# A change to a kernel

A Trainium2 kernel in raw Bass for eight cores. Each change is traced through the code before it is run; then its result is given, and at the end why.

## The inputs

From the reference program:

~~~python
kernel_name = 'mk_macaron_d1_jaxref_4096_70c49c'
~~~

The reference program's inputs, by name, type and shape, before any split over the cores:

~~~text
L0_attn_x: float32 [2, 4096, 4096]
L0_attn_Wq: float32 [4096, 4096]
L0_attn_Wk: float32 [128, 4096]
L0_attn_Wv: float32 [128, 4096]
L0_attn_Wo: float32 [4096, 4096]
L0_ffn_W_base: float32 [4096, 4096]
L0_ffn_b_base: float32 [4096]
L0_ffn_W_router: float32 [8, 4096]
L0_ffn_A: float32 [8, 16, 4096]
L0_ffn_B: float32 [8, 4096, 16]
~~~

## The kernel

This version passes the check below. Parts that the changes do not touch are left out, as marked.

~~~python
import numpy as np
import concourse.bass as bass
import concourse.mybir as mybir
from concourse.bass_utils import run_bass_kernel_spmd
from contextlib import ExitStack
F32 = mybir.dt.float32
BF16 = mybir.dt.bfloat16
AX = mybir.AxisListType
ALU = mybir.AluOpType
ACT = mybir.ActivationFunctionType
D = 4096
NC = 32
H = 32
DH = 128
OWN = 1024
EXT = 1536
NKC = EXT // 128
SCALE = 1.0 / float(np.sqrt(128.0))
EPS = 1e-5
AW = 56784
def resh(ap, shape):
    names = [chr(97 + i) for i in range(len(shape))]
    return ap.rearrange("p (" + " ".join(names) + ") -> p " + " ".join(names),
                        **{n: s for n, s in zip(names, shape)})
class Region:
    def __init__(self, t, off, words):
        self.t, self.off, self.end = t, off, off + words
    def f32(self, words, shape=None):
        o = self.off
        self.off += words
        assert self.off <= self.end, (self.off, self.end)
        ap = self.t[:, o:o + words]
        return resh(ap, shape) if shape else ap
    def bf16(self, n, shape=None):
        ap = self.f32((n + 1) // 2).bitcast(BF16)
        return resh(ap, shape) if shape else ap
    def sub(self, words):
        o = self.off
        self.off += words
        assert self.off <= self.end, (self.off, self.end)
        return Region(self.t, o, words)
    def again(self):
        return Region(self.t, self.off, self.end - self.off)
def program(T):
    nc = bass.Bass("TRN2", target_bir_lowering=False, dynamic_dma_scratch_size=2048)
    dt = lambda n, s, d=F32, k="ExternalInput": nc.dram_tensor(n, s, d, kind=k).ap()
# ... lines 47 to 66 left out
    E = ctx.enter_context
    arena = E(nc.sbuf_tensor("arena", [128, AW], F32))
    PS = E(nc.psum_tensor("PS", [128, 4096], F32))
    bank = lambda b: PS[:, b * 512:(b + 1) * 512]
    bankh = lambda b: PS[:, b * 512:(b + 1) * 512].bitcast(BF16)
    tk = lambda t: slice(t * 512, (t + 1) * 512)
    root = Region(arena, 0, AW)
    cst = root.sub(1488)
    XCR = [root.sub(8192) for _ in range(3)]
    OR = root.sub(16384)
    WR = [root.sub(2048) for _ in range(3)]
    SGR = root.sub(4096)
    KVR = root.sub(4096)
# ... lines 80 to 91 left out
    vmb = cst.bf16(NKC)
    a01 = cst.f32(16)
    eyef = cst.f32(128)
    rst = cst.f32(NC * 8)
# ... lines 96 to 128 left out
    sqr = o1.sub(1024)
    f1["sqs"] = [sqr.again().f32(1024)[:, k * 512:(k + 1) * 512] for k in range(2)]
    vTb = [sqr.bf16(512) for _ in range(2)]
    OT = OR.again().bf16(2 * H * 512, (2, H, 512))
    x1r = XCR[1].again()
    f2 = dict(ar=x1r.bf16(NC * 136, (NC, 136)), bb=x1r.bf16(D),
              xs=[x1r.f32(512) for _ in range(4)], tmp=[x1r.f32(512) for _ in range(2)],
              hw=x1r.bf16(OWN))
    kv2 = KVR.again()
    f2.update(acc1=kv2.f32(1024), acc2=kv2.f32(1024), sqs=[kv2.f32(512) for _ in range(2)],
              rh=kv2.f32(1024))
    FF = {"f1": f1, "wo": f2, "f2": f2}
    kvr = KVR.again()
    krb = kvr.bf16(EXT)
    vext = kvr.bf16(NKC * 130, (NKC, 130))
    tab = [[kvr.f32(512) for _ in range(2)] for _ in range(2)]
    tab = {0: tab[0], 1: tab[1], 2: tabh}
    att = XCR[2].again()
    sgb = [att.bf16(3072) for _ in range(2)]
    rt1 = [att.f32(512) for _ in range(2)]
    rt2 = [att.f32(512) for _ in range(2)]
    qrb = [att.bf16(512) for _ in range(2)]
    utm = [att.f32(128) for _ in range(4)]
    obf = [att.bf16(128) for _ in range(8)]
    usm = [att.f32(8) for _ in range(2)]
    x2v = XCR[2].again().f32(8192)
    xbuf = [KVR.again().f32(4096), x2v[:, 0:4096], x2v[:, 4096:8192], SGR.again().f32(4096)]
    up0 = XCR[0].again().f32(8192)
    x2s = [up0[:, 4096 + k * 1024:4096 + (k + 1) * 1024] for k in range(4)]
    x2s += [x2v[:, k * 1024:(k + 1) * 1024] for k in range(8)]
    upo = OR.again().f32(8192)
    x2s += [upo[:, k * 1024:(k + 1) * 1024] for k in range(8)]
    xc3 = [xc[0], xc[2]]
    NAMES = ["cst", "setup", "cast", "rcopy", "pcopy", "hwcopy", "acczero",
             "moments", "sqrt", "normed", "turned", "mturn", "dmul", "hwt", "evac", "acc",
             "mlow", "mrcol", "mhwt", "mk", "mout", "mstat",
             "sq", "meanback", "varback", "ln", "rs1", "tables", "kvhalf", "krope", "vmul", "vdone",
             "mkv", "mvt", "c1v", "c1p", "mq", "rope", "qadd", "msc", "sig", "mav", "comb", "mtr", "ocopy",
             "c2v", "c2p"]
    NAMES += ["stg%d" % k for k in range(2)] + ["xa%d" % k for k in range(4)] + ["xb%d" % k for k in range(4)]
    NAMES += ["xs%d" % k for k in range(4)] + ["st%d" % k for k in range(4)]
    NAMES += ["rg%d" % k for k in range(8)] + ["ry%d" % k for k in range(20)] + ["cs%d" % k for k in range(2)]
    S = {n: E(nc.semaphore("s_" + n)) for n in NAMES}
    C = {n: 0 for n in NAMES}
    def up(name, key, by=1):
        C[name] += by
        T[name, key] = C[name]
        return S[name], by
    def at(name, key):
        return S[name], T.get((name, key), 1)
    TK, TV, TQ, TO, TF = 32, 33, 34, 66, 98
    halves = [(0, 0), (0, 1), (1, 0), (1, 1), ("wa", 0), ("wa", 1), (2, 0), (2, 1), ("bs", 0), ("bs", 1)]
    halves += [(k, hf) for k in range(3, TO + 7) for hf in range(2)] + [("wa2", 0), ("wa2", 1)]
    halves += [(TO + 7, 0), (TO + 7, 1), ("bs2", 0), ("bs2", 1)]
    halves += [(k, hf) for k in range(TO + 8, TF + 32) for hf in range(2)]
    HALF = {key: m for m, key in enumerate(halves)}
    def half_src(key):
        k, hf = key
        cols = slice(hf * 2048, (hf + 1) * 2048)
        if k in ("wa", "wa2"):
            return wa_h[:, cols]
        if k in ("bs", "bs2"):
# ... lines 191 to 202 left out
    def half_dst(key):
        k, hf = key
        ch = slice(hf * 16, (hf + 1) * 16)
        if k == "wa":
            return f1["ar"][:, ch, 0:128]
        if k == "wa2":
            return f2["ar"][:, ch, 0:128]
        if k == "bs":
            return resh(f1["bb"], (NC, 128))[:, ch, :]
        if k == "bs2":
            return resh(f2["bb"], (NC, 128))[:, ch, :]
        return wring[k % 3][:, ch, :]
    order1 = [(of, t) for t in range(3) for of in range(3)]
# ... lines 216 to 222 left out
    EV = [("f1",) + p for p in order1] + [("wo",) + p for p in ordero] + [("f2",) + p for p in order2]
    EN = {key: n for n, key in enumerate(EV)}
    MM = [("f1",) + p for p in order1] + [("wo",) + p for p in ordero] + [("f2",) + p for p in prods2]
    MN = {key: n for n, key in enumerate(MM)}
    def bank_of(key):
        base = {"f1": 0, "wo": 96, "f2": 96}[key[0]]
        return (MN[key] - base) % 4
    def before_in_bank(key):
        n = MN[key] - 4
        return MM[n] if n >= 0 and (key[0] != "wo" or n >= 96) else None
    tile_last = {}
    for of in range(32):
        tile_last[of] = ("mk", ("f1", of, 2 if of < 29 else 1))
        tile_last[TO + of] = ("mout", ("wo", of, 1))
        tile_last[TF + of] = ("mk", ("f2", of, 1))
    tile_last[TK] = ("mkv", (1, 0))
    tile_last[TV] = ("mkv", (1, 1))
    for h in range(H):
        tile_last[TQ + h] = ("mq", 2 * h + 1)
    xslot = [0, 1, 2, 0, 1, 2, 0, 1, 2, 0, 3, 0]
    x1_seq = [(t, c) for t in (2, 0, 1) for c in range(0, NC, 2)]
    x1_slot = [n % 8 if n < 32 else n % 4 for n in range(48)]
    x1_after, nx = [], 8
    for n in range(48):
        x1_after.append([])
        while nx < 48 and nx - (8 if nx < 36 else 4) <= n:
            x1_after[n].append(nx)
            nx += 1
    x1_of = {}
    for n, (t, c) in enumerate(x1_seq):
        x1_of[(t, c)] = x1_of[(t, c + 1)] = n
    c1 = lambda n: "c1p" if n % 4 == 3 else "c1v"
    MB = {2: (6, 4), 0: (7, 5), 1: (6, 4)}
    x2_seq = [(t, c) for t in range(2) for c in range(0, NC, 2)]
    x2_slot = [n if n < 12 else 12 + (n - 12) % 8 for n in range(32)]
    x2_after, nx = [], 20
    for n in range(32):
        x2_after.append([])
        while nx < 32 and nx - 8 <= n:
            x2_after[n].append(nx)
            nx += 1
    x2_of = {}
    for n, (t, c) in enumerate(x2_seq):
        x2_of[(t, c)] = x2_of[(t, c + 1)] = n
    c2 = lambda n: "c2p" if n % 4 == 3 else "c2v"
    MB2 = {0: (6, 4), 1: (7, 5)}
    NU = 2 * H
    SC_AT = [13, 15, 18, 23, 26, 29]
    SB = [(2,), (3,), (4,), (5,), (0, 1), (6, 7)]
    AV_AT = {0: 0, 4: 1, 16: 2, 21: 3}
    kv_bank = {2: (0, 1), 0: (2, 3), 1: (4, 5)}
    def ext_slot(e):
        return 8 + e if e < 2 else (e - 2 if e < 10 else e)
    def s_col(j, p):
        if 2 <= j <= 5:
            return (j - 2) * 512 + p * 128
        if j < 2:
            return 2048 + j * 256 + p * 128
        return 2560 + (j - 6) * 256 + (p - 2) * 128
    def sc_bank(u, k):
        return 2 + (6 * u + k) % 3
    def sync(sy):
        sy.dma_start(out=eyef, in_=eye_h).then_inc(*up("cst", 0, 16))
        sy.dma_start(out=bh, in_=bb_h).then_inc(*up("cst", 1, 16))
        sy.dma_start(out=vmf, in_=vm_h).then_inc(*up("cst", 2, 16))
        sy.dma_start(out=a01, in_=a01_h).then_inc(*up("cst", 3, 16))
        sy.dma_start(out=rst, in_=wr_h).then_inc(*up("cst", 4, 16))
        def half(*key):
            m = HALF[key]
            if m >= 2:
                sy.wait_ge(*at("cast", m - 2))
            if m in (10, 11):
                sy.wait_ge(*at("normed", 10))
            sy.dma_start(out=stg[m % 2], in_=half_src(key)).then_inc(*up("stg%d" % (m % 2), m, 16))
        def tile(k):
            half(k, 0)
            half(k, 1)
        def piece(i):
            k = xslot[i]
            if i == 10:
                sy.wait_ge(*at("cast", HALF[("bs", 1)]))
            earlier = [j for j in range(i) if xslot[j] == k]
            if earlier:
                sy.wait_ge(*at("normed", earlier[-1]))
            sy.dma_start(out=xbuf[k][:, 0:2048], in_=xp_h[i][:, 0:2048]).then_inc(*up("xa%d" % k, i, 16))
            sy.dma_start(out=xbuf[k][:, 2048:4096], in_=xp_h[i][:, 2048:4096]).then_inc(*up("xb%d" % k, i, 16))
        def residual(n):
# ... lines 310 to 312 left out
            k = n % 4
            if stage == "wo" and n - 96 < 4:
                sy.wait_ge(*at("mq", NU - 1))
            elif n >= 4:
                sy.wait_ge(*at("st%d" % k, n - 4))
# ... lines 318 to 327 left out
        def x1_load(n):
# ... lines 329 to 336 left out
            if n < 8:
                sy.wait_ge(*at("hwcopy", ("f1", 2)))
                sy.wait_ge(*at("mturn", (10, 3)))
                sy.wait_ge(*at("normed", 11))
            sy.dma_start(out=resh(ring4[k], (2, 512)), in_=x1h[t, c:c + 2].rearrange("c p n -> p c n")
                         ).then_inc(*up("rg%d" % k, n, 16))
        def x1_loads_behind(first, count):
            for n in range(first, first + count):
                for m in x1_after[n]:
                    x1_load(m)
# ... lines 347 to 380 left out
        def residual1(n):
            if n < 96:
                residual(n)
# ... lines 384 to 399 left out
        def table(t, j, earlier):
            sy.wait_ge(*at("mk", ("f1", 31, 1)))
            if earlier is not None:
                sy.wait_ge(*at("tables", (earlier, 1)))
            sy.dma_start(out=csr[2 * j], in_=cos_h[t]).then_inc(*up("cs%d" % j, (t, 0), 16))
            sy.dma_start(out=csr[2 * j + 1], in_=sin_h[t]).then_inc(*up("cs%d" % j, (t, 1), 16))
# ... lines 406 to 420 left out
        def x2_load(n):
# ... lines 422 to 428 left out
            if n < 12:
                sy.wait_ge(*at("mtr", NU - 1))
                sy.wait_ge(*at("ocopy", NU - 1))
                sy.wait_ge(*at("comb", (NU - 1, 3)))
                sy.wait_ge(*at("qadd", NU - 1))
                sy.wait_ge(*at("mq", NU - 1))
            else:
                sy.wait_ge(*at("mout", ("wo", 31, 0)))
            sy.dma_start(out=resh(x2s[k], (2, 512)), in_=x2h[t, c:c + 2].rearrange("c p n -> p c n")
                         ).then_inc(*up("ry%d" % k, n, 16))
        def x2_loads_behind(first, count):
            for n in range(first, first + count):
                for m in x2_after[n]:
                    x2_load(m)
        def residualo(n):
            if n < 160:
                residual(n)
# ... lines 446 to 495 left out
        for of in range(3, 32):
            if of > 3 and of + 3 < 32:
                tile(TF + of + 3)
            for t in range(2):
# ... lines 500 to 504 left out
    def gpsimd(q):
# ... lines 506 to 508 left out
        def store(stage, of, t, sums=True):
            n = EN[stage, of, t]
            f = FF[stage]
            xs = f["xs"][n % 4]
            dst = {"f1": x1h, "wo": x2h, "f2": out_h}[stage]
            q.wait_ge(*at("evac", n))
            q.dma_start(out=dst[t, of], in_=xs).then_inc(*up("st%d" % (n % 4), n, 16))
            if sums:
                a1 = f["acc1"][:, tk(t)]
                a2 = f["acc2"][:, tk(t)]
                if (stage, t) in last_sum:
                    q.wait_ge(*at("acc", ("a2", last_sum[stage, t])))
                q.tensor_tensor(a1, a1, xs, ALU.add).then_inc(*up("acc", ("a1", n)))
                q.wait_ge(*at("sq", n))
                q.tensor_tensor(a2, a2, f["sqs"][n % 2], ALU.add).then_inc(*up("acc", ("a2", n)))
                last_sum[stage, t] = n
        for t in range(3):
# ... lines 526 to 530 left out
        def center1(first, count):
            for n in range(first, first + count):
                if n % 4 == 3:
                    t, c = x1_seq[n]
                    q.wait_ge(*at("rg%d" % x1_slot[n], n))
                    q.wait_ge(*at("meanback", ("f1", t)))
                    q.wait_ge(*at("mk", ("f1", 31, t)))
                    q.tensor_tensor(xc[t][:, c:c + 2, :], resh(ring4[x1_slot[n]], (2, 512)),
                                    f1["acc1"][:, tk(t)].unsqueeze(1).broadcast_to([128, 2, 512]),
                                    ALU.subtract).then_inc(*up("c1p", n))
        store("f1", 29, 2, False)
        store("f1", 30, 2, False)
        store("f1", 31, 2, False)
        center1(0, 2)
        store("f1", 29, 0, False)
        center1(2, 5)
        store("f1", 30, 0, False)
        center1(7, 5)
        store("f1", 31, 0, False)
        center1(12, 4)
        store("f1", 29, 1, False)
        center1(16, 5)
        store("f1", 30, 1, False)
        center1(21, 5)
        store("f1", 31, 1, False)
        center1(26, 22)
        for u in range(NU):
            q.wait_ge(*at("rope", u))
            if u >= 2:
                q.wait_ge(*at("sig", (u - 2, 5)))
            q.tensor_tensor(qrb[u % 2], rt1[u % 2], rt2[u % 2], ALU.add).then_inc(*up("qadd", u))
        q.wait_ge(*at("acczero", "wo"))
        q.drain()
        store("wo", 0, 0)
        store("wo", 0, 1)
        for of in range(1, 29):
            for t in range(2):
                store("wo", of, t)
        def center2(first, count):
            for n in range(first, first + count):
                if n % 4 == 3:
                    t, c = x2_seq[n]
                    q.wait_ge(*at("ry%d" % x2_slot[n], n))
                    q.wait_ge(*at("meanback", ("wo", t)))
                    if n >= 8:
                        q.wait_ge(*at("c2v", 2))
                        q.wait_ge(*at("c2p", 3))
                    if n >= 16:
                        q.wait_ge(*at("c2v", 10))
                        q.wait_ge(*at("c2p", 11))
                    q.tensor_tensor(xc3[t][:, c:c + 2, :], resh(x2s[x2_slot[n]], (2, 512)),
                                    f2["acc1"][:, tk(t)].unsqueeze(1).broadcast_to([128, 2, 512]),
                                    ALU.subtract).then_inc(*up("c2p", n))
# ... lines 584 to 597 left out
    def scalar(a):
        def cast(*key, parts=1, behind=None):
            m = HALF[key]
            k, hf = key
            if behind is not None:
                a.wait_ge(*behind)
            a.wait_ge(*at("stg%d" % (m % 2), m))
            if not isinstance(k, str) and k >= 3 and hf == 0:
                a.wait_ge(*at(*tile_last[k - 3]))
            src, dst = resh(stg[m % 2], (16, 128)), half_dst(key)
            n = 16 // parts
            for j in range(parts - 1):
                a.activation(dst[:, j * n:(j + 1) * n, :], src[:, j * n:(j + 1) * n, :], ACT.Copy)
            a.activation(dst[:, 16 - n:16, :], src[:, 16 - n:16, :], ACT.Copy).then_inc(*up("cast", m))
        def tile(k, parts=1):
            cast(k, 0, parts=parts)
            cast(k, 1, parts=parts)
        def deviation(i):
            a.wait_ge(*at("moments", i))
            a.activation(std[i % 2], meanvar[i % 2][:, 1:2], ACT.Sqrt, bias=eps4, scale=4.0).then_inc(*up("sqrt", i))
        def turned(i):
            t, p = i // 4, i % 4
            for g in range(4):
                a.wait_ge(*at("mturn", (i, g)))
                a.activation(xc[t][:, 8 * g:8 * g + 8, p * 128:(p + 1) * 128],
                             resh(bankh(6 + g % 2)[:, 0:1024], (8, 128)), ACT.Copy).then_inc(*up("turned", (i, g)))
        def gate(stage, t):
            if stage == "f2":
                a.wait_ge(*at("mrcol", t))
                if t > 0:
                    a.wait_ge(*at("hwt", (stage, t - 1)))
                a.activation(rcol, bank(6)[:, 0:4], ACT.Copy).then_inc(*up("rcopy", t))
            a.wait_ge(*at("dmul", (stage, t)))
            a.activation(p1, dm, ACT.Sigmoid, scale=2.0)
            a.activation(p2, dm, ACT.Sigmoid, scale=-2.0).then_inc(*up("pcopy", (stage, t)))
        def hwcopy(stage, t):
            a.wait_ge(*at("mhwt", (stage, t)))
            a.activation(FF[stage]["hw"][:, tk(t)], bankh(4)[:, 0:512], ACT.Copy).then_inc(*up("hwcopy", (stage, t)))
        def sq(stage, of, t):
            n = EN[stage, of, t]
            f = FF[stage]
            a.wait_ge(*at("evac", n))
            if stage == "wo" and n - 96 < 2:
                a.wait_ge(*at("acczero", "wo"))
            elif n >= 2:
                a.wait_ge(*at("acc", ("a2", n - 2)))
            a.activation(f["sqs"][n % 2], f["xs"][n % 4], ACT.Square).then_inc(*up("sq", n))
        def late(stage, of, t):
            n = EN[stage, of, t]
            f = FF[stage]
            s = f["sqs"][n % 2].bitcast(BF16)
            a.wait_ge(*at("evac", n))
            ps, po, pt = EV[n - 2]
            if po < 29:
                a.wait_ge(*at("acc", ("a2", n - 2)))
            else:
                a.wait_ge(*at("mstat", (ps, pt, po - 29)))
            a.activation(s[:, 0:512], f["xs"][n % 4], ACT.Copy)
            a.activation(s[:, 512:1024], f["xs"][n % 4], ACT.Square).then_inc(*up("sq", n))
        def stat(stage, t, mb):
            f = FF[stage]
            a.wait_ge(*at("mstat", (stage, t, 2)))
            a.activation(f["acc1"][:, tk(t)], bank(mb), ACT.Copy)
            a.activation(f["acc2"][:, tk(t)], bank(mb), ACT.Square).then_inc(*up("meanback", (stage, t)))
        for i in range(3):
            deviation(i)
# ... lines 664 to 669 left out
        a.wait_ge(*at("cst", 4))
        a.activation(f1["ar"][:, :, 128:136], resh(rst, (NC, 8)), ACT.Copy)
        cast("wa", 0)
        cast("wa", 1)
# ... lines 674 to 716 left out
        def rs1(t):
            a2 = f1["acc2"][:, tk(t)]
            a.wait_ge(*at("varback", ("f1", t)))
            a.activation(a2, a2, ACT.Ln, bias=eps1, scale=1.0).then_inc(*up("ln", ("f1", t)))
            a.wait_ge(*at("ln", ("f1", t)))
            a.activation(a2, a2, ACT.Exp, scale=-0.5).then_inc(*up("rs1", t))
        stat("f1", 1, 6)
        rs1(2)
        rs1(0)
        tile(TQ + 1)
        rs1(1)
        def ocopy(u):
            a.wait_ge(*at("mtr", u))
            if u == 0:
                a.wait_ge(*at("vdone", 1))
                for of, t in ((31, 0), (31, 2), (31, 1), (30, 1), (29, 1)):
                    n = EN["f1", of, t]
                    a.wait_ge(*at("st%d" % (n % 4), n))
                a.wait_ge(*at("c1p", 47))
            a.activation(OT[:, u % 2, u // 2, :], bankh(7)[:, 0:512], ACT.Copy).then_inc(*up("ocopy", u))
        def sigmoid(u, k):
            a.wait_ge(*at("msc", (u, k)))
            if u >= 2:
                a.wait_ge(*at("mav", (u - 2, 3)))
            a.activation(sgb[u % 2][:, k * 512:(k + 1) * 512], bank(sc_bank(u, k)), ACT.Sigmoid,
                         scale=SCALE).then_inc(*up("sig", (u, k)))
        for u in range(NU):
            if u < NU - 1:
                cast(TQ + 2 + u // 2, u % 2, parts=2)
            else:
                cast(TO + 1, 1, parts=2)
            if u >= 2:
                ocopy(u - 2)
            for k in range(6):
                sigmoid(u, k)
        tile(TO + 2)
        ocopy(NU - 2)
        ocopy(NU - 1)
        sq("wo", 0, 0)
        for of in range(1, 29):
            if of > 1:
                tile(TO + of + 2)
            if of == 4:
                a.wait_ge(*at("mq", NU - 1))
                a.activation(f2["ar"][:, :, 128:136], resh(rst, (NC, 8)), ACT.Copy)
            for t in range(2):
                if of == 1 and t == 0:
                    tile(TO + 3)
                    sq("wo", 0, 1)
                sq("wo", of, t)
                if of in (4, 5) and t == 0:
                    name = "wa2" if of == 4 else "bs2"
                    cast(name, 0)
                    cast(name, 1)
# ... lines 771 to 781 left out
        def rs2(t):
            rh = f2["rh"][:, tk(t)]
            a.wait_ge(*at("varback", ("wo", t)))
            a.activation(rh, f2["acc2"][:, tk(t)], ACT.Ln, bias=eps4, scale=4.0).then_inc(*up("ln", ("wo", t)))
            a.wait_ge(*at("ln", ("wo", t)))
            a.activation(rh, rh, ACT.Exp, scale=-0.5).then_inc(*up("rs1", ("wo", t)))
# ... lines 788 to 801 left out
    def vector(v):
# ... lines 803 to 810 left out
        v.drain()
        v.tensor_scalar(bh, bh, 0.5, None, ALU.mult)
        v.memset(f1["acc1"], 0.0)
        v.memset(f1["acc2"], 0.0).then_inc(*up("acczero", "f1"))
        def normalise(i):
# ... lines 816 to 830 left out
            v.tensor_scalar(xnt[j], x, meanvar[j][:, 0:1], rstd[j], ALU.subtract,
                            ALU.mult).then_inc(*up("normed", i))
        arv = resh(PS[:, 4 * 512:6 * 512], (4, 256))
        b8 = lambda x: x.unsqueeze(2).broadcast_to([128, 4, 8])
        def gating(stage, t):
# ... lines 836 to 849 left out
            else:
                v.tensor_tensor(dm, m1, m2, ALU.subtract)
                v.drain()
                v.wait_ge(*at("rcopy", t))
                v.tensor_tensor(dm, dm, rcol, ALU.mult).then_inc(*up("dmul", (stage, t)))
            v.wait_ge(*at("pcopy", (stage, t)))
            v.scalar_tensor_tensor(eq1, eq1, 2.0, b8(p1), ALU.mult, ALU.mult)
# ... lines 857 to 861 left out
            if (stage, t) != ("f1", 0):
                v.wait_ge(*at("mhwt", (stage, t - 1) if t > 0 else ("f1", 2)))
            for p in range(3):
                v.tensor_tensor(h4[:, p], resh(arv[:, p, 0:128], (8, 16)),
                                eq1[:, p, :].unsqueeze(2).broadcast_to([128, 8, 16]), ALU.mult)
            v.tensor_tensor(h4[:, 3], resh(arv[:, 3, 0:128], (8, 16)),
                            eq1[:, 3, :].unsqueeze(2).broadcast_to([128, 8, 16]),
                            ALU.mult).then_inc(*up("hwt", (stage, t)))
        def evac(stage, of, t):
            key = (stage, of, t)
# ... lines 872 to 877 left out
            if stage == "wo":
                v.tensor_tensor(xs, b, xs, ALU.add).then_inc(*up("evac", n))
            elif stage == "f1":
                v.scalar_tensor_tensor(xs, b, bh[:, of:of + 1], xs, ALU.add, ALU.add).then_inc(*up("evac", n))
            else:
                if of == 0:
                    v.wait_ge(*at("rs1", ("wo", t)))
                v.tensor_tensor(b, b, f["rh"][:, tk(t)], ALU.mult)
                v.drain()
                v.scalar_tensor_tensor(xs, b, bh[:, of:of + 1], xs, ALU.add, ALU.add).then_inc(*up("evac", n))
        def varback(stage, t, sb):
            a2 = FF[stage]["acc2"][:, tk(t)]
            v.wait_ge(*at("meanback", (stage, t)))
            v.tensor_tensor(a2, bank(sb), a2, ALU.subtract).then_inc(*up("varback", (stage, t)))
        for i in range(4):
            normalise(i)
# ... lines 894 to 909 left out
        def center1(first, count):
            for n in range(first, first + count):
                if n % 4 != 3:
                    t, c = x1_seq[n]
                    v.wait_ge(*at("rg%d" % x1_slot[n], n))
                    if n % 16 == 0:
                        v.wait_ge(*at("meanback", ("f1", t)))
                        v.wait_ge(*at("mk", ("f1", 31, t)))
                    v.tensor_tensor(xc[t][:, c:c + 2, :], resh(ring4[x1_slot[n]], (2, 512)),
                                    bank(MB[t][0]).unsqueeze(1).broadcast_to([128, 2, 512]),
                                    ALU.subtract).then_inc(*up("c1v", n))
        evac("f1", 29, 2)
        evac("f1", 30, 2)
# ... lines 923 to 936 left out
        evac("f1", 31, 1)
        def tables(t, j):
            a2 = f1["acc2"][:, tk(t)]
            v.wait_ge(*at("cs%d" % j, (t, 1)))
            v.wait_ge(*at("rs1", t))
            v.tensor_tensor(tab[t][0], csr[2 * j], a2, ALU.mult)
            v.tensor_tensor(tab[t][1], csr[2 * j + 1], a2, ALU.mult).then_inc(*up("tables", (t, 1)))
            v.drain()
        def rotate(src, tb, r1, r2):
            v.tensor_tensor(r1, src, tb[0], ALU.mult)
            v.tensor_tensor(r2[0:64], src[64:128], tb[1][0:64], ALU.mult)
            return v.tensor_tensor(r2[64:128], src[0:64], tb[1][64:128], ALU.mult)
        def keys(t):
            v.wait_ge(*at("mkv", (t, 0)))
            if t == 2:
                v.wait_ge(*at("c1v", 30))
                v.wait_ge(*at("c1p", 31))
            rotate(bank(kv_bank[t][0]), tab[t], f1["tmp"][0], f1["tmp"][1]).then_inc(*up("kvhalf", (t, 0)))
            v.drain()
            v.tensor_tensor(krb[:, tk(t)], f1["tmp"][0], f1["tmp"][1], ALU.add).then_inc(*up("krope", t))
        def values(t):
            j = t % 2
            v.wait_ge(*at("mkv", (t, 1)))
            if t == 2:
                v.wait_ge(*at("mstat", ("f1", 1, 2)))
            if t == 0:
                v.wait_ge(*at("mvt", 2))
            v.tensor_tensor(vTb[j], bank(kv_bank[t][1]), f1["acc2"][:, tk(t)],
                            ALU.mult).then_inc(*up("vmul", t))
        def values_back(t):
            sl = slice(t * 4, t * 4 + 4)
            v.wait_ge(*at("mvt", t))
            v.tensor_tensor(vext[:, sl, 0:128], resh(bankh(7)[:, 0:512], (4, 128)),
                            vmb[:, sl].unsqueeze(2).broadcast_to([128, 4, 128]), ALU.mult)
            v.tensor_copy(vext[:, sl, 128:129], vmb[:, sl].unsqueeze(2)).then_inc(*up("vdone", t))
        center1(26, 3)
        varback("f1", 1, 4)
        tables(2, 0)
        center1(29, 3)
        keys(2)
        center1(32, 4)
        values(2)
        center1(36, 3)
        tables(0, 1)
        values_back(2)
        keys(0)
        center1(39, 4)
        values(0)
        center1(43, 5)
        v.memset(vext[:, :, 129:130], 0.0)
        values_back(0)
        tables(1, 0)
        keys(1)
        values(1)
        values_back(1)
        def rope(u):
            j = u % 2
            v.wait_ge(*at("mq", u))
            if u >= 2:
                v.wait_ge(*at("qadd", u - 2))
            rotate(bank(j), tab[j], rt1[j], rt2[j]).then_inc(*up("rope", u))
        def combine(u, p):
            U = bank(5 + p % 2)
            j = p % 2
            sm = usm[j]
            s0 = U[:, 128:129]
            win = bass.AP(s0.tensor, s0.offset, [s0.ap[0], (130, 2), (130, 2)])
            Q = (u % 2) * 4 + p
            ob = obf[(u % 2) * 4 + p]
            v.wait_ge(*at("mav", (u, p)))
            v.reduce_sum(sm[:, 0:2], win, axis=AX.X)
            v.drain()
            v.reciprocal(sm[:, 2:4], sm[:, 0:2])
            v.drain()
            v.tensor_tensor(sm[:, 4:6], sm[:, 2:4], a01[:, 2 * Q:2 * Q + 2], ALU.mult)
            v.drain()
            v.tensor_tensor(sm[:, 6:7], sm[:, 4:5], sm[:, 5:6], ALU.add)
            r1, r2 = utm[2 * j], utm[2 * j + 1]
            v.tensor_scalar(r1, U[:, 0:128], sm[:, 4:5], None, ALU.mult)
            v.drain()
            v.scalar_tensor_tensor(r2, U[:, 130:258], sm[:, 6:7], r1, ALU.mult, ALU.add)
            v.drain()
            if u >= 2 and p == 0:
                v.wait_ge(*at("mtr", u - 2))
            v.scalar_tensor_tensor(ob, U[:, 260:388], sm[:, 5:6], r2,
                                   ALU.mult, ALU.add).then_inc(*up("comb", (u, p)))
        for u in range(NU + 1):
            if u < NU:
                rope(u)
            if u >= 1:
                for p in range(4):
                    combine(u - 1, p)
        v.wait_ge(*at("mav", (NU - 1, 3)))
        v.memset(f2["acc1"], 0.0)
        v.memset(f2["acc2"], 0.0).then_inc(*up("acczero", "wo"))
        for of, t in ordero[:58]:
            evac("wo", of, t)
        def center2(first, count):
            for n in range(first, first + count):
                if n % 4 != 3:
                    t, c = x2_seq[n]
                    v.wait_ge(*at("ry%d" % x2_slot[n], n))
                    if n % 16 == 0:
                        v.wait_ge(*at("meanback", ("wo", t)))
                    if n == 8:
                        v.wait_ge(*at("c2p", 3))
                    if n == 16:
                        v.wait_ge(*at("c2p", 11))
                    v.tensor_tensor(xc3[t][:, c:c + 2, :], resh(x2s[x2_slot[n]], (2, 512)),
                                    bank(MB2[t][0]).unsqueeze(1).broadcast_to([128, 2, 512]),
                                    ALU.subtract).then_inc(*up("c2v", n))
        evac("wo", 29, 0)
        evac("wo", 30, 0)
        evac("wo", 31, 0)
        varback("wo", 0, 4)
        center2(0, 3)
# ... lines 1053 to 1068 left out
    def tensor(t_):
        pe = t_
        def weights(k, c):
            if c == 0:
                pe.wait_ge(*at("cast", HALF[(k, 0)]))
            if c == 16:
                pe.wait_ge(*at("cast", HALF[(k, 1)]))
# ... lines 1076 to 1090 left out
        def lowrank(stage, xct, t, p):
            b, o = 4 + p // 2, (p % 2) * 256
            dst = bank(b)[:, o:o + 136]
            ar = FF[stage]["ar"]
            cols = slice(p * 128, (p + 1) * 128)
            if stage == "f1":
                pe.wait_ge(*at("turned", (4 * t + p, 3)))
                if t == 0 and p == 0:
                    pe.wait_ge(*at("cast", HALF[("wa", 1)]))
                if t > 0 and p == 0:
                    pe.wait_ge(*at("hwcopy", ("f1", t - 1)))
                if t > 0 and p == 2:
                    pe.wait_ge(*at("hwt", ("f1", t - 1)))
            else:
                if t == 0 and p == 0:
                    pe.wait_ge(*at("cast", HALF[("bs2", 1)]))
                    pe.wait_ge(*at("varback", ("wo", 0)))
                if t == 0 and p == 2:
                    pe.wait_ge(*at("varback", ("wo", 1)))
                if t == 1 and p == 0:
                    pe.wait_ge(*at("hwcopy", ("f2", 0)))
            for c in range(NC - 1):
                pe.matmul(dst, xct[:, c, cols], ar[:, c, :], start=(c == 0), stop=False)
            pe.matmul(dst, xct[:, 31, cols], ar[:, 31, :], start=False, stop=True).then_inc(*up("mlow", (stage, t, p)))
        def rcolumn(t):
            rh = f2["rh"][:, tk(t)]
            pe.wait_ge(*at("rs1", ("wo", t)))
            if t == 1:
                pe.wait_ge(*at("rcopy", 0))
            for p in range(3):
                pe.matmul(bank(6)[:, p:p + 1], rh[0:1, p * 128:(p + 1) * 128], one1[0:1, 0:1], start=True, stop=True)
            pe.matmul(bank(6)[:, 3:4], rh[0:1, 384:512], one1[0:1, 0:1], start=True,
                      stop=True).then_inc(*up("mrcol", t))
        def gtrans(stage, t):
            pe.wait_ge(*at("hwt", (stage, t)))
            for p in range(3):
                pe.transpose(bankh(4)[:, p * 128:(p + 1) * 128], hwt[:, p * 128:(p + 1) * 128], idb)
            pe.transpose(bankh(4)[:, 384:512], hwt[:, 384:512], idb).then_inc(*up("mhwt", (stage, t)))
        def products(key, xct, k, between=None, stop=False, last=True):
            w = wring[k % 3]
            b = bank(bank_of(key))
# ... lines 1132 to 1134 left out
            for c in range(NC):
                weights(k, c)
                mm = pe.matmul(b, w[:, c, :], xct[:, c, :], start=(c == 0), stop=(stop and c == NC - 1))
                if c == NC - 1:
                    mm.then_inc(*up("mout" if stop else "mk", key))
                if between is not None:
                    between(c)
        def bias(key):
            stage, of, t = key
            f = FF[stage]
            if of < 3:
                pe.wait_ge(*at("hwcopy", (stage, t)))
            pe.matmul(bank(bank_of(key)), f["bb"][:, of * 128:(of + 1) * 128], f["hw"][:, tk(t)], start=False,
                      stop=True).then_inc(*up("mout", key))
# ... lines 1149 to 1161 left out
        def lowranks(t):
            for p in range(4):
                lowrank("f1", xc[t], t, p)
# ... lines 1165 to 1198 left out
        def stat1(t, n):
            def between(c):
                if c == 18:
                    if n == 0 and t == 2:
                        pe.wait_ge(*at("turned", (11, 3)))
                        pe.wait_ge(*at("hwcopy", ("f1", 2)))
                        pe.wait_ge(*at("hwt", ("f1", 2)))
                    stat("f1", t, n, *MB[t])
            return between
        def stat11(c):
            if c == 18:
                pe.wait_ge(*at("c1v", 14))
                pe.wait_ge(*at("varback", ("f1", 2)))
                stat("f1", 1, 0, *MB[1])
        def group1(of, t, between=None):
            products(("f1", of, t), xc[t], of, between)
            bias(("f1", of, t))
# ... lines 1216 to 1223 left out
        group1(31, 1, stat11)
        def keyval(t, which, between=None):
            k = (TK, TV)[which]
            w = wring[k % 3]
# ... lines 1228 to 1238 left out
            for c in range(NC):
# ... lines 1240 to 1242 left out
                weights(k, c)
                mm = pe.matmul(bank(b), w[:, c, :], xc[t][:, c, :], start=(c == 0), stop=(c == NC - 1))
                if c == NC - 1:
                    mm.then_inc(*up("mkv", (t, which)))
                if between is not None:
                    between(c)
        def vtrans(t):
            pe.wait_ge(*at("vmul", t))
            if t == 2:
                pe.wait_ge(*at("c1v", 30))
                pe.wait_ge(*at("c1p", 31))
            if t == 0:
                pe.wait_ge(*at("vdone", 2))
            if t == 1:
                pe.wait_ge(*at("vdone", 0))
            for p in range(3):
                pe.transpose(bankh(7)[:, p * 128:(p + 1) * 128], vTb[t % 2][:, p * 128:(p + 1) * 128], idb)
            pe.transpose(bankh(7)[:, 384:512], vTb[t % 2][:, 384:512], idb).then_inc(*up("mvt", t))
        def stat12(c):
            if c == 10:
                stat("f1", 1, 1, *MB[1])
            if c == 18:
                stat("f1", 1, 2, *MB[1])
        keyval(2, 0, stat12)
        keyval(2, 1)
        keyval(0, 0)
        keyval(0, 1)
        vtrans(2)
        def queries(u, between=None):
            h, hf = u // 2, u % 2
            w = wring[(TQ + h) % 3]
            if u >= 2:
                pe.wait_ge(*at("rope", u - 2))
            else:
                pe.wait_ge(*at(*(("kvhalf", (2, 0)) if u == 0 else ("vmul", 2))))
            for c in range(NC):
                if h == 0 and c % 2 == 0:
                    n = x1_of[(hf, c)]
                    pe.wait_ge(*at(c1(n), n))
                weights(TQ + h, c)
                mm = pe.matmul(bank(u % 2), w[:, c, :], xc[hf][:, c, :], start=(c == 0), stop=(c == NC - 1))
                if c == NC - 1:
                    mm.then_inc(*up("mq", u))
                if between is not None:
                    between(c)
        def score(u, k):
            b = sc_bank(u, k)
            js = SB[k]
            nq = 512 if len(js) == 1 else 256
            if k == 0:
                pe.wait_ge(*at("qadd", u))
            if u == 0 and k < 3:
                pe.wait_ge(*at("vdone", 1))
            else:
                pe.wait_ge(*at("sig", (u, k - 3) if k >= 3 else (u - 1, k + 3)))
            for i, j in enumerate(js):
                s = ext_slot(4 * (u % 2) + j)
                q0 = 0 if j <= 5 else 256
                mm = pe.matmul(bank(b)[:, i * nq:(i + 1) * nq], krb[:, s * 128:(s + 1) * 128],
                               qrb[u % 2][:, q0:q0 + nq], start=True, stop=True)
                if i == len(js) - 1:
                    mm.then_inc(*up("msc", (u, k)))
        def weigh(u, p):
            b = bank(5 + p % 2)
            if p == 0:
                pe.wait_ge(*at("sig", (u, 5)))
            if p >= 2:
                pe.wait_ge(*at("comb", (u, p - 2)))
            elif u > 0:
                pe.wait_ge(*at("comb", (u - 1, p + 2)))
            for i in range(6):
                j = 2 * (p // 2) + i
                o = s_col(j, p)
                mm = pe.matmul(b[:, (i // 2) * 130:(i // 2) * 130 + 130], sgb[u % 2][:, o:o + 128],
                               vext[:, ext_slot(4 * (u % 2) + j), :], start=(i % 2 == 0), stop=(i % 2 == 1))
            mm.then_inc(*up("mav", (u, p)))
        def otrans(u):
            pe.wait_ge(*at("comb", (u, 3)))
            if u > 0:
                pe.wait_ge(*at("ocopy", u - 1))
            for p in range(3):
                pe.transpose(bankh(7)[:, p * 128:(p + 1) * 128], obf[(u % 2) * 4 + p], idb)
            pe.transpose(bankh(7)[:, 384:512], obf[(u % 2) * 4 + 3], idb).then_inc(*up("mtr", u))
        def attend(u):
            def between(c):
                if u >= 1 and c in AV_AT:
                    weigh(u - 1, AV_AT[c])
                if u >= 2 and c == 2:
                    otrans(u - 2)
                if u < NU and c in SC_AT:
                    score(u, SC_AT.index(c))
            return between
        queries(0)
        keyval(1, 0)
        keyval(1, 1)
        vtrans(0)
        vtrans(1)
        for u in range(NU - 1):
            queries(u + 1, attend(u))
        def first(t, u, between):
            pe.wait_ge(*at("ocopy", u - 3))
            pe.wait_ge(*at("rope", u - 2 if t == 1 else u - 1))
            w = wring[TO % 3]
            for c in range(31):
                weights(TO, c)
                pe.matmul(bank(t), w[:, c, :], OT[:, t, c, :], start=(c == 0), stop=False)
                between(c)
        def last_head(t):
            pe.wait_ge(*at("ocopy", NU - 2 + t))
            pe.matmul(bank(t), wring[TO % 3][:, 31, :], OT[:, t, 31, :], start=False,
                      stop=True).then_inc(*up("mout", ("wo", 0, t)))
        first(0, NU - 1, attend(NU - 1))
        first(1, NU, attend(NU))
        last_head(0)
        otrans(NU - 1)
        def stat2(t, n):
            def between(c):
                if c == 18:
                    if n == 0 and t == 0:
                        pe.wait_ge(*at("sig", (NU - 1, 5)))
                        pe.wait_ge(*at("comb", (NU - 1, 3)))
                    stat("wo", t, n, *MB2[t])
            return between
        for of in range(1, 29):
            for t in range(2):
                if of == 1:
                    pe.wait_ge(*at("sig", (NU - 1, 3 + t)))
                products(("wo", of, t), OT[:, t], TO + of, stop=True)
                if of == 1 and t == 0:
                    last_head(1)
        products(("wo", 29, 0), OT[:, 0], TO + 29, stop=True)
# ... lines 1374 to 1377 left out
        products(("wo", 31, 1), OT[:, 1], TO + 31, stat2(1, 1), stop=True)
        def centred(t, between=None):
            def run(c):
                if between is not None:
                    between(c)
                if c % 2 == 1 and c < 31:
                    n = x2_of[(t, c + 1)]
                    pe.wait_ge(*at(c2(n), n))
            pe.wait_ge(*at(c2(16 * t), 16 * t))
            return run
        def group2(of, t, between=None):
            products(("f2", of, t), xc3[t], TF + of, between)
        group2(0, 0, centred(0, stat2(1, 2)))
# ... lines 1391 to 1414 left out
    with nc.Block() as block:
# ... lines 1416 to 1418 left out
        block.vector(vector)
        block.tensor(tensor)
    return nc, ctx
def build():
    T = {}
    program(T)[1].close()
    known = dict(T)
    made = program(T)
    assert known == T
    return made
def _rope_tables(pos):
    inv = 1.0 / (10000.0 ** (np.arange(0, DH, 2, dtype=np.float32) / np.float32(DH)))
    f = np.outer(pos.astype(np.float32), inv)
    cos = np.zeros((len(pos), DH), dtype=np.float32)
    sin = np.zeros((len(pos), DH), dtype=np.float32)
    cos[:, 0::2] = np.cos(f); cos[:, 1::2] = np.cos(f)
    sin[:, 0::2] = np.sin(f); sin[:, 1::2] = np.sin(f)
    return cos, sin
def _tiles(w):
    o, i = w.shape
    return np.ascontiguousarray(
        w.reshape(o // 128, 128, i // 128, 128).transpose(0, 3, 2, 1)).reshape(o // 128, 128, i)
def kernel(L0_attn_x, L0_attn_Wq, L0_attn_Wk, L0_attn_Wv, L0_attn_Wo,
           L0_ffn_W_base, L0_ffn_b_base, L0_ffn_W_router, L0_ffn_A, L0_ffn_B):
    x = np.asarray(L0_attn_x, np.float32)
    B, S, _ = x.shape
# ... lines 1445 to 1504 left out
~~~

## The check

Each version is built for the chip and then run in the instruction-level simulator with its race detector on. The run must end, and the outputs must be finite and agree with the reference within bounds. A version can fail by a data race, a semaphore race, a deadlock, NaN or inf, wrong values, a read of memory that it has not written, or a refusal by the build. The simulator fills memory that was never written with NaN and refuses most reads of bytes that still belong to an earlier tile. The race detector takes semaphore waits and drains, with what follows from them, as order. Queue order serves between TensorE's matmuls and transposes, except in the row-tile case below; on another engine it does not order a compute instruction's write after an earlier compute instruction's read, whatever the distance. It also counts as data races, when nothing orders them, two engines on one PSUM bank and 32-partition quadrant, reads included; two matmuls from different row tiles of one tiling mode into one bank and quadrant; and two Pool instructions in which different Q7 cores both read or both write the same 16 partitions, the cores being counted from each operand's start partition. A wait on an engine's compute instruction covers its earlier compute instructions. Most reads of SBUF or PSUM bytes last written under another tensor's name are refused, padding included.

## Change 1, to the kernel above

~~~diff
--- before.py
+++ after.py
@@ -150,7 +150,7 @@
     qrb = [att.bf16(512) for _ in range(2)]
     utm = [att.f32(128) for _ in range(4)]
     obf = [att.bf16(128) for _ in range(8)]
-    usm = [att.f32(8) for _ in range(2)]
+    usm = [att.f32(16) for _ in range(2)]
     x2v = XCR[2].again().f32(8192)
     xbuf = [KVR.again().f32(4096), x2v[:, 0:4096], x2v[:, 4096:8192], SGR.again().f32(4096)]
     up0 = XCR[0].again().f32(8192)
@@ -163,7 +163,7 @@
              "moments", "sqrt", "normed", "turned", "mturn", "dmul", "hwt", "evac", "acc",
              "mlow", "mrcol", "mhwt", "mk", "mout", "mstat",
              "sq", "meanback", "varback", "ln", "rs1", "tables", "kvhalf", "krope", "vmul", "vdone",
-             "mkv", "mvt", "c1v", "c1p", "mq", "rope", "qadd", "msc", "sig", "mav", "comb", "mtr", "ocopy",
+             "mkv", "mvt", "c1v", "c1p", "mq", "rope", "qshift", "qmul", "qadd", "msc", "sig", "mav", "comb", "mtr", "ocopy",
              "c2v", "c2p"]
     NAMES += ["stg%d" % k for k in range(2)] + ["xa%d" % k for k in range(4)] + ["xb%d" % k for k in range(4)]
     NAMES += ["xs%d" % k for k in range(4)] + ["st%d" % k for k in range(4)]
@@ -267,9 +267,9 @@
     c2 = lambda n: "c2p" if n % 4 == 3 else "c2v"
     MB2 = {0: (6, 4), 1: (7, 5)}
     NU = 2 * H
-    SC_AT = [13, 15, 18, 23, 26, 29]
+    SC_AT = [16, 18, 20, 23, 26, 29]
     SB = [(2,), (3,), (4,), (5,), (0, 1), (6, 7)]
-    AV_AT = {0: 0, 4: 1, 16: 2, 21: 3}
+    AV_AT = {3: 0, 5: 1, 17: 2, 19: 3}
     kv_bank = {2: (0, 1), 0: (2, 3), 1: (4, 5)}
     def ext_slot(e):
         return 8 + e if e < 2 else (e - 2 if e < 10 else e)
@@ -555,6 +555,11 @@
         store("f1", 31, 1, False)
         center1(26, 22)
         for u in range(NU):
+            q.wait_ge(*at("qshift", u))
+            if u == 0:
+                q.wait_ge(*at("tables", (1, 1)))
+            q.tensor_tensor(rt2[u % 2], rt2[u % 2], tab[u % 2][1], ALU.mult).then_inc(*up("qmul", u))
+            q.wait_ge(*at("qmul", u))
             q.wait_ge(*at("rope", u))
             if u >= 2:
                 q.wait_ge(*at("sig", (u - 2, 5)))
@@ -740,7 +745,14 @@
                 a.wait_ge(*at("mav", (u - 2, 3)))
             a.activation(sgb[u % 2][:, k * 512:(k + 1) * 512], bank(sc_bank(u, k)), ACT.Sigmoid,
                          scale=SCALE).then_inc(*up("sig", (u, k)))
+        def qshift(u):
+            a.wait_ge(*at("rope", u))
+            if u >= 2:
+                a.wait_ge(*at("qadd", u - 2))
+            a.activation(rt2[u % 2][0:64], bank(u % 2)[64:128], ACT.Copy)
+            a.activation(rt2[u % 2][64:128], bank(u % 2)[0:64], ACT.Copy).then_inc(*up("qshift", u))
         for u in range(NU):
+            qshift(u)
             if u < NU - 1:
                 cast(TQ + 2 + u // 2, u % 2, parts=2)
             else:
@@ -994,38 +1006,40 @@
             v.wait_ge(*at("mq", u))
             if u >= 2:
                 v.wait_ge(*at("qadd", u - 2))
-            rotate(bank(j), tab[j], rt1[j], rt2[j]).then_inc(*up("rope", u))
+            v.tensor_tensor(rt1[j], bank(j), tab[j][0], ALU.mult).then_inc(*up("rope", u))
         def combine(u, p):
-            U = bank(5 + p % 2)
-            j = p % 2
-            sm = usm[j]
-            s0 = U[:, 128:129]
-            win = bass.AP(s0.tensor, s0.offset, [s0.ap[0], (130, 2), (130, 2)])
+            sm = usm[p // 2]
+            s0 = bank(5)[:, 128:129]
+            win = bass.AP(s0.tensor, s0.offset, [s0.ap[0], (512, 2), (130, 2), (130, 2)])
             Q = (u % 2) * 4 + p
-            ob = obf[(u % 2) * 4 + p]
-            v.wait_ge(*at("mav", (u, p)))
-            v.reduce_sum(sm[:, 0:2], win, axis=AX.X)
+            v.wait_ge(*at("mav", (u, p + 1)))
+            v.reduce_sum(resh(sm[:, 0:4], (2, 2)), win, axis=AX.X)
             v.drain()
-            v.reciprocal(sm[:, 2:4], sm[:, 0:2])
+            v.reciprocal(sm[:, 4:8], sm[:, 0:4])
             v.drain()
-            v.tensor_tensor(sm[:, 4:6], sm[:, 2:4], a01[:, 2 * Q:2 * Q + 2], ALU.mult)
+            v.tensor_tensor(sm[:, 8:12], sm[:, 4:8], a01[:, 2 * Q:2 * Q + 4], ALU.mult)
             v.drain()
-            v.tensor_tensor(sm[:, 6:7], sm[:, 4:5], sm[:, 5:6], ALU.add)
-            r1, r2 = utm[2 * j], utm[2 * j + 1]
-            v.tensor_scalar(r1, U[:, 0:128], sm[:, 4:5], None, ALU.mult)
+            v.tensor_tensor(sm[:, 12:14], resh(sm[:, 8:12], (2, 2))[:, :, 0], resh(sm[:, 8:12], (2, 2))[:, :, 1],
+                            ALU.add)
+            for i in range(2):
+                v.tensor_scalar(utm[2 * i], bank(5 + i)[:, 0:128], sm[:, 8 + 2 * i:9 + 2 * i], None, ALU.mult)
             v.drain()
-            v.scalar_tensor_tensor(r2, U[:, 130:258], sm[:, 6:7], r1, ALU.mult, ALU.add)
+            for i in range(2):
+                v.scalar_tensor_tensor(utm[2 * i + 1], bank(5 + i)[:, 130:258], sm[:, 12 + i:13 + i], utm[2 * i],
+                                       ALU.mult, ALU.add)
             v.drain()
             if u >= 2 and p == 0:
                 v.wait_ge(*at("mtr", u - 2))
-            v.scalar_tensor_tensor(ob, U[:, 260:388], sm[:, 5:6], r2,
-                                   ALU.mult, ALU.add).then_inc(*up("comb", (u, p)))
+            for i in range(2):
+                v.scalar_tensor_tensor(obf[(u % 2) * 4 + p + i], bank(5 + i)[:, 260:388],
+                                       sm[:, 9 + 2 * i:10 + 2 * i], utm[2 * i + 1],
+                                       ALU.mult, ALU.add).then_inc(*up("comb", (u, p + i)))
         for u in range(NU + 1):
             if u < NU:
                 rope(u)
             if u >= 1:
-                for p in range(4):
-                    combine(u - 1, p)
+                combine(u - 1, 0)
+                combine(u - 1, 2)
         v.wait_ge(*at("mav", (NU - 1, 3)))
         v.memset(f2["acc1"], 0.0)
         v.memset(f2["acc2"], 0.0).then_inc(*up("acczero", "wo"))
@@ -1273,6 +1287,7 @@
             w = wring[(TQ + h) % 3]
             if u >= 2:
                 pe.wait_ge(*at("rope", u - 2))
+                pe.wait_ge(*at("qshift", u - 2))
             else:
                 pe.wait_ge(*at(*(("kvhalf", (2, 0)) if u == 0 else ("vmul", 2))))
             for c in range(NC):
@@ -1327,7 +1342,7 @@
             def between(c):
                 if u >= 1 and c in AV_AT:
                     weigh(u - 1, AV_AT[c])
-                if u >= 2 and c == 2:
+                if u >= 2 and c == 6:
                     otrans(u - 2)
                 if u < NU and c in SC_AT:
                     score(u, SC_AT.index(c))
@@ -1342,6 +1357,7 @@
         def first(t, u, between):
             pe.wait_ge(*at("ocopy", u - 3))
             pe.wait_ge(*at("rope", u - 2 if t == 1 else u - 1))
+            pe.wait_ge(*at("qshift", u - 2 if t == 1 else u - 1))
             w = wring[TO % 3]
             for c in range(31):
                 weights(TO, c)
~~~

### Trace

1. Hunks in order.
 - `usm`: two tiles of 8 words become two of 16, in `att` (XCR[2]).
 - `NAMES`: adds `qshift` and `qmul`.
 - `SC_AT`, `AV_AT`: scores move to c=16,18,20,23,26,29; weighs move to c=3,5,17,19.
 - Pool loop: new in-place multiply of `rt2[u%2]` by `tab[u%2][1]`, increments `qmul`, then waits on it.
 - ScalarE: new `qshift(u)`, two half copies from bank u%2 to `rt2[u%2]`, before the cast of each trip.
 - VectorE: `rope` keeps only the cosine product; `combine` handles p and p+1 over banks 5 and 6.
 - TensorE: `queries` and `first` also wait on `qshift`; `otrans` moves to c=6.

2. Space and names. `att` now holds sgb 3072, rt1 1024, rt2 1024, qrb 512, utm 512, obf 512 and usm 32 words, which is 6688 of 8192. The printed lists give about 97 semaphores, against the 256 on the core that the Trainium skill's overview page states, of which some are reserved. Nothing is tight.

3. Is the rotated value unchanged? Before: `r2[0:64] = src[64:128] * tb[1][0:64]`, and the mirror for the upper half. Now ScalarE copies `bank(u % 2)[64:128]` to `rt2[0:64]` and `[0:64]` to `[64:128]` in fp32, and Pool multiplies all 128 partitions by `tab[u % 2][1]`. The products match. Pool touches only SBUF, as it must; ScalarE reads PSUM at fp32, which is allowed. Both Pool instructions start at partition 0, so each Q7 core keeps its own partitions.

4. Does Pool read the sine table before it is written? At u=0 it waits on `tables (1,1)`. VectorE issues tables(2,0), tables(0,1), tables(1,0), so that wait covers `tab[0]` and `tab[1]`. It is needed only once, since nothing rewrites these tables inside the loop.

5. Are the `rt2` reuses ordered? For u=2, `qshift(2)` waits on `rope 2` and `qadd 0`. `qadd 0` is Pool's add, after its wait on `qmul 0`, so both Pool reads and the in-place write have finished. The in-place write follows `qshift u`. The add follows `qmul u`, a semaphore wait, and `rope u` for rt1. `rope(u)` still waits on `qadd u-2` before rewriting rt1. All pairs are closed.

6. Banks 0 and 1. VectorE reads bank u%2 in `rope(u)`; ScalarE reads it only after `rope u`, so the two readers do not meet. The PSUM page warns that even two readers on one bank and quadrant collide, so this wait matters. `queries(2)` into bank 0 waits on `rope 0` and `qshift 0`. At the end, `first(0, 63)` waits on `rope 62` and `qshift 62` for bank 0. But `first(1, 64)` waits only on index 62, while bank 1 last held queries(63). Is `qshift(63)` ordered before it? Inside `first(0, 63)`, `attend(63)` runs `score(63, 0)` at c=16 with `wait_ge(qadd 63)`. That follows from `qmul 63`, and that from `qshift 63`. The earlier wait on the same queue covers it.

7. `combine` arithmetic. The window has steps (512,2),(130,2),(130,2) from bank 5 column 128: in each bank columns 128+258, then 258+388. That is three free dims, all columns written by `weigh` (3 x 130). Sums go to sm[0:4], reciprocals to 4:8, products to 8:12. `a01[:, 2*Q:2*Q+4]` reaches at most column 16 at Q=6, its width. sm[12]=8+9 and sm[13]=10+11. Scalars 8+2i, 12+i and 9+2i correspond to the old columns 4, 6 and 5. The values agree.

8. `combine` hazards. A drain stands between each producer and its reader: reciprocal, product, add, first product, second, last. `utm` is now shared by the p=0 and p=2 calls. utm[1] and utm[3] are read by the last op at p=0 and rewritten at p=2 after that call's drains, so no read is left open. `usm[p//2]` is reused only by the next u, with drains in between. obf: the p=0 call waits on `mtr u-2` before writing, and the p=2 call follows it with drains.

9. Banks 5 and 6 against `weigh`. `combine(u,0)` waits on `mav (u,1)`, so both banks are filled. `weigh(u,2)` waits on `comb (u,0)`, raised by the last reader of bank 5; bank 6 is still being read then, but weigh 2 writes bank 5. `weigh(u,3)` waits on `comb (u,1)`. The next u's weigh 0 and 1 wait on `comb (u,2)` and `(u,3)`.

10. Can the new order deadlock? Take trip u=10. TensorE runs `queries(11, attend(10))`: weigh(9,0) at 3, weigh(9,1) at 5, otrans(8) at 6, score(10,0) at 16, weigh(9,2) at 17, weigh(9,3) at 19.
 - weigh(9,2) needs `comb (9,0)`; VectorE has passed `rope(10)` because `mq 10` is done, and mav(9,1) came at c=5. Its obf wait, mtr(7), was met in attend(9).
 - score(10,0) needs `qadd 10`, through `qshift(10)`, whose own waits are on rope 10 and qadd 8.
 - score(10,3) at 23 needs `sig (10,0)`, behind `ocopy(8)`, which needs otrans(8) at 6.
 - The cast of trip 10, hf=0, waits on mq 9.
 Trip 0 has neither weigh nor otrans. `first` reaches c=30, past the last score at 29; its otrans calls also fall inside.

11. Trip 0 deserves another look. `cast(TQ+2, 0)` now sits behind `rope(0)`, hence behind tables(1,0) and every `center1` on VectorE. Could sync hold the cosine load or an x1 load behind a half waiting on that cast? A half waits on `cast m-2`, so only a load placed after the half (TQ+3, 0) would be caught. That part of sync's order is left out. In the old order any load behind (TQ+3, 1), waiting on `cast(TQ+2, 1)` of trip 1, would already have been stuck through the sigmoids, so only a narrow slot is exposed.

12. Later owners of these bytes. tab[0][1] spans KVR words 2060 to 2572, inside the later `sqs`. ScalarE writes it after `acczero wo`, which follows mav(63,3), hence sig(63,5), msc, qadd 63 and qmul 63. x2 loads over `att` wait on `qadd 63` and `comb (63,3)`, covering rt2 and usm.

13. Weighing: no printed pair is left unordered, and the values are kept. The riskiest new access is ScalarE's read of banks 0 and 1, closed by `pe.wait_ge(*at("qshift", u - 2))` and, at the tail, by score(63,0)'s wait on qadd. The remaining doubt is a deadlock at trip 0 through unseen sync order. A pass is expected.

Verdict before the run: it passes the check (chance of passing: 84 in 100).

### Result

The version passed the check. It also gave the right result on a Trainium2 chip.

## Why change 1 passed

A near version failed with a data race:

~~~text
PsumBankConflict: PSUM bank conflict (core 0): Activation READ(PS) and the earlier DVE READ(PS) both use PSUM bank 0, partitions 64-95, and nothing orders them: the earlier instruction is DVE instruction #348 and engine Activation is only synchronized with DVE instructions through #347.
Prior Instruction I-6997 : DVE TensorTensor out=[dt.float32@arena_set+20944:[[56784, 128], [1, 512]]] in=[dt.float32@PS_set:[[4096, 128], [1, 512]], dt.float32@arena_set+54236:[[56784, 128], [1, 512]]] op=AluOpType.mult  update:S[s_rope]++1
[cut]
~~~

From that version to this one:

~~~diff
--- before.py
+++ after.py
@@ -268,7 +268,7 @@
     MB2 = {0: (6, 4), 1: (7, 5)}
     NU = 2 * H
-    SC_AT = [13, 15, 18, 21, 24, 27]
+    SC_AT = [16, 18, 20, 23, 26, 29]
     SB = [(2,), (3,), (4,), (5,), (0, 1), (6, 7)]
-    AV_AT = {2: 0, 4: 1, 14: 2, 17: 3}
+    AV_AT = {3: 0, 5: 1, 17: 2, 19: 3}
     kv_bank = {2: (0, 1), 0: (2, 3), 1: (4, 5)}
     def ext_slot(e):
@@ -747,7 +747,5 @@
                          scale=SCALE).then_inc(*up("sig", (u, k)))
         def qshift(u):
-            a.wait_ge(*at("mq", u))
-            if u == 0:
-                a.wait_ge(*at("vdone", 1))
+            a.wait_ge(*at("rope", u))
             if u >= 2:
                 a.wait_ge(*at("qadd", u - 2))
~~~

The weakest place is bank 0 or 1 after `queries(u)`, which now has two readers. VectorE reads it in `rope(u)`, and ScalarE reads its two halves in `qshift(u)`. Both depend on `mq u`, so waiting on that alone leaves the two reads free to overlap. `a.wait_ge(*at("rope", u))` makes ScalarE start after the VectorE product has completed.

The near version waited on `mq`, plus `vdone 1` at u=0. Its message names a VectorE read of PS at offset 0 that updates `s_rope` and writes arena+20944, which is `rt1[0]`. The other operand, 54236, is `tab[0][0]`. The opposing read at partitions 64-95 is likely `bank(u % 2)[64:128]`. The pair is likely trip 0: #347 fits the `tensor_copy` that ends `values_back(1)`, the instruction before `rope(0)` in VectorE order and the one that raises `vdone 1`.

The rule, in the message and in the check, is that two engines may not touch one bank and quadrant unordered, reads included. The Trainium skill's PSUM page measured the same for ScalarE against VectorE reads on trn2, with an error raised and wrong data, so the near fault would likely harm a chip (not run).

TensorE's rewrite is held by `pe.wait_ge(*at("qshift", u - 2))`, and at the tail by score(63,0)'s wait on `qadd 63`.

The trace in hindsight. Step 6 decided it: ScalarE reads only after `rope u`, and the PSUM page's rule on two readers makes that wait necessary. Step 13 is incomplete in naming the guard: the `pe.wait_ge` on `qshift` holds off only TensorE's rewrite, and the pair that failed nearby is closed by `a.wait_ge(*at("rope", u))`.

Recounts agree: 97 semaphores, 6688 words of `att`, `a01` read up to its 16 columns, and `tab[0][1]` at 2060 to 2572.

Step 11 rested on left-out sync lines. The finished run settles its doubt about a load stuck behind half (TQ+3, 0): there is no deadlock.

To carry over. When part of a PSUM read moves to a second engine and both engines read one bank and quadrant, check that one reader is ordered after the other's completion and not just after the matmul, and that the next matmul into the bank is ordered after both readers, directly or through another wait that follows from them.
